# A change to a kernel

A Trainium2 kernel in raw Bass. Each change is traced through the code before it is run; then its result is given, and at the end why.

## The inputs

From the reference program:

~~~python
kernel_name = 'mk_gnn_resnorm_d4_gnn_r32_793c2e'
~~~

The reference program's inputs, by name, type and shape:

~~~text
x: float32 [3125, 256]
src: int32 [53125]
dst: int32 [53125]
edge_attr_32: float32 [53125, 32]
edge_type_3: int32 [53125]
edge_type_8: int32 [53125]
node_type_4: int32 [3125]
L0_gnn_k_linears: float32 [4, 256, 256]
L0_gnn_q_linears: float32 [4, 256, 256]
L0_gnn_v_linears: float32 [4, 256, 256]
L0_gnn_a_linears: float32 [4, 256, 256]
L0_gnn_relation_att: float32 [8, 4, 64, 64]
L0_gnn_relation_msg: float32 [8, 4, 64, 64]
L0_gnn_relation_pri: float32 [8, 4]
L0_gnn_skip: float32 [4]
L1_gnn_W_gc: float32 [256, 256]
L1_gnn_b_gc: float32 [256]
L1_gnn_W_res: float32 [256, 256]
L1_gnn_b_res: float32 [256]
L1_gnn_Wg: float32 [256, 64]
L1_gnn_bg: float32 [64]
L1_gnn_w1: float32 [64, 256, 512]
L1_gnn_b1: float32 [64, 512]
L1_gnn_w2: float32 [64, 512, 256]
L1_gnn_b2: float32 [64, 256]
L1_gnn_gamma: float32 [256]
L1_gnn_beta: float32 [256]
L2_gnn_W: float32 [256, 256]
L2_gnn_b: float32 [256]
L2_gnn_bn_w: float32 [256]
L2_gnn_bn_b: float32 [256]
L3_gnn_weights: float32 [3, 3, 256, 256]
L3_gnn_roots: float32 [3, 256, 256]
L3_gnn_biases: float32 [3, 256]
L3_gnn_edge_w: float32 [32, 256]
L3_gnn_edge_b: float32 [256]
~~~

## The kernel

This version passes the check below. Parts that the changes do not touch are left out, as marked.

~~~python
from contextlib import ExitStack
import concourse.bass as bass
from concourse import mybir
F32 = mybir.dt.float32
BF16 = mybir.dt.bfloat16
I32 = mybir.dt.int32
ALU = mybir.AluOpType
ACT = mybir.ActivationFunctionType
AX = mybir.AxisListType.X
N, E, D = 3125, 53125, 256
P = 125
NODE_TILES = N // P
EDGE_TILES = E // P
RING = 10
SLOTS = -(-(EDGE_TILES + NODE_TILES - 1) // RING) * RING
ROUNDS = SLOTS // RING
# ... lines 17 to 28 stand in the diff
SLOT_C, SLOT_P = 5, SLOTS // 5
BIG = 1e30
LN_EPS = 1e-5
def ds(i, n):
    return bass.ds(i, n)
class Chain:
    def __init__(self, eng, sem):
        self.eng, self.sem, self.base, self.n = eng, sem, 0, 0
    def at(self, base):
        self.base, self.n = base, 0
    def __call__(self, ins):
        self.n += 1
        ins.then_inc(self.sem, 1)
        self.eng.wait_ge(self.sem, self.base + self.n)
# ... lines 43 to 47 left out
    with eng.Fori(1, NODE_TILES // 2) as k:
        body(2 * k + 1, 1, k)
        body(2 * k + 2, 0, k + 1)
def by_slots(eng, body, slots=SLOTS):
    body(0, 0)
    with eng.Fori(1, slots // RING - 1) as i:
        body(i * RING, i)
    body(slots - RING, slots // RING - 1)
def before_end(s, r, ahead, slots=SLOTS):
    return not isinstance(s, int) or s + r + ahead < slots
def col(table, s, n=1):
    return table[:, s:s + n] if isinstance(s, int) else table[:, ds(s, n)]
# ... lines 60 to 71 stand in the diff
                do = Chain(v, dve)
                do(v.memset(c.ones[:, :], 1.0))
                v.wait_ge(made, 2)
                do(v.tensor_copy(c.iota[:, :], iota_i[:, :]))
                do(v.tensor_copy(c.part[:, :], part_i[:, :]))
                do(v.tensor_scalar(c.ident[:, :], c.iota[:, 0:128], c.part[:, :], None, ALU.is_equal))
                do(v.tensor_copy(c.ident16[:, :], c.ident[:, :]))
                do(v.tensor_scalar(c.below[:, :], c.iota[:, 0:128], c.part[:, :], None, ALU.is_gt))
def slot_tables(nc, c):
    with ExitStack() as ctx:
        def sb(name, shape, dt=F32):
            return ctx.enter_context(nc.sbuf_tensor(name, shape, dt))
# ... lines 84 to 98 left out
        load, pool_done, dve = c.sem("edge_loads"), c.sem("slot_iotas"), c.sem("slot_chain")
        blank, ask, mm_done, picked = (c.sem(n) for n in ("neighbours_blank", "table_asked", "table_mm", "picked"))
# ... lines 101 to 104 left out
        with nc.Block() as block:
# ... lines 106 to 123 left out
            def _(pool):
                pool.iota(slot_i[:, :], [[1, WSLOTS]], base=0, channel_multiplier=0).then_inc(pool_done, 1)
                pool.iota(row_i[:, :], [[JP, JC]], base=0, channel_multiplier=1).then_inc(pool_done, 1)
                pool.iota(border_i[:, :], [[1, WINS]], base=0, channel_multiplier=0).then_inc(pool_done, 1)
            @block.vector
            def _(v):
# ... lines 130 to 142 left out
                for turn, (width, tiles, slots, tables) in enumerate(kinds):
# ... lines 144 to 146 left out
                    v.sem_inc(ask, 1)
# ... lines 148 to 151 left out
                    v.sem_inc(ask, 1)
# ... lines 153 to 158 left out
                    v.sem_inc(ask, 1)
# ... lines 160 to 202 left out
                    v.sem_inc(ask, 1)
# ... lines 204 to 220 left out
def project(nc, c):
    with ExitStack() as ctx:
        def sb(name, shape, dt=F32):
            return ctx.enter_context(nc.sbuf_tensor(name, shape, dt))
# ... lines 225 to 231 left out
        load, cleared, dve, xm_ready, proj, proj_out, rel_mm, rel_act, rel_dve, rel_w = (
            c.sem(n) for n in ("proj_loads", "rel_cleared", "proj_chain", "masked_x", "projected", "proj_copied",
                               "related", "related_by_act", "related_by_dve", "rel_weights"))
        stored = [c.sem("kv_stored0"), c.sem("kv_stored1")]
        with nc.Block() as block:
            @block.sync
            def _(sp):
# ... lines 239 to 249 left out
                def body(t, b, uses):
                    sp.wait_ge(rel_act, 4 * t + 4)
                    sp.wait_ge(rel_dve, 4 * t + 4)
                    for k, table in enumerate((c.key_table, c.msg_table)):
                        to = table.rearrange("(r n) d -> n r d", r=RELS)
                        to = to[t * P:(t + 1) * P] if isinstance(t, int) else to[ds(t * P, P)]
                        sp.dma_start(to, stage[:, b, :, k * D:(k + 1) * D]).then_inc(stored[b], 16)
                by_tiles(sp, body)
                sp.wait_ge(stored[0], 32 * 13)
                sp.wait_ge(stored[1], 32 * 12)
            @block.vector
            def _(v):
# ... lines 262 to 270 left out
                v.sem_inc(rel_w, 1)
                def body(t, b, uses):
# ... lines 273 to 280 left out
                    for r in range(1, RELS, 2):
                        v.wait_ge(rel_mm, RELS * t + r + 1)
                        if r == 1 and known(t, 2):
                            v.wait_ge(stored[b], 32 * uses)
# ... lines 285 to 287 left out
            def _(a):
                def body(t, b, uses):
                    a.wait_ge(proj, t + 1)
                    tile = slice(t, t + 1) if isinstance(t, int) else ds(t, 1)
                    a.copy(c.nodes_b[:, tile, :], c.ps[0][0:P, 0:D].unsqueeze(1)).then_inc(proj_out, 1)
# ... lines 293 to 297 left out
                    for r in range(0, RELS, 2):
                        a.wait_ge(rel_mm, RELS * t + r + 1)
                        if r == 0 and known(t, 2):
                            a.wait_ge(stored[b], 32 * uses)
                        a.copy(stage[:, b, r, :], c.ps[3 + r % 4][0:P, :]).then_inc(rel_act, 1)
                by_tiles(a, body)
            @block.tensor
            def _(pe):
                def body(t, b, uses):
# ... lines 307 to 309 left out
                    steps = [(y, k) for y in range(NTYPES) for k in range(KC)]
# ... lines 311 to 333 left out
def gather_rows(pool, rows, ring, ring_used, copied, table, filled, let_go, slots=SLOTS):
    def body(s, i):
        for r in range(RING):
            if r % GROUP == 0:
                pool.wait_ge(copied, RING // GROUP * i + r // GROUP + 1)
                pool.sem_inc(let_go, 1)
            if known(s, 1):
                pool.wait_ge(ring_used, s + r - RING + 1)
                pool.sem_inc(let_go, 1)
            pool.indirect_dma_start(ring[:, r, :], None, table,
                                    bass.IndirectOffsetOnAxis(rows[:, r:r + 1], 0)).then_inc(filled[r], 16)
    by_slots(pool, body, slots)
def copy_rows(a, s, i, r, table, rows, filled, copied):
    if known(s, 1):
# ... lines 348 to 353 stand in the diff
            copy_rows(a, s, i, r, table, rows, filled, copied)
    by_slots(a, body, slots)
def one_hot(v, c, hot, s, r, hot_ready, key=None, columns=P, ahead=0):
    v.tensor_scalar(hot[:, (r + ahead) % RING, :], c.iota[0:P, 0:columns],
                    col(c.dloc if key is None else key, s + r + ahead), None, ALU.is_equal).then_inc(hot_ready, 1)
def attention_scores(nc, c):
    with ExitStack() as ctx:
        def sb(name, shape, dt=F32):
            return ctx.enter_context(nc.sbuf_tensor(name, shape, dt))
        keys = sb("keys", [P, RING, D])
        rows = sb("rows_a", [P, RING], I32)
        hot = sb("hot16", [P, RING, P], BF16)
        hot_t = sb("hot_t", [P, 2, P])
        prod = sb("prod", [P, BUFS, D])
        filled = [c.sem(f"keys_in{r}") for r in range(RING)]
        copied, let_go, hot_ready, turned, hot_t_ready, q_ready, prod_done, scored = (
            c.sem(n) for n in ("rows_copied_a", "pool_seen_a", "hot_ready_a", "turned_a", "hot_t_ready", "q_ready",
                               "prod_done", "scored"))
        with nc.Block() as block:
            @block.gpsimd
            def _(pool):
                gather_rows(pool, rows, keys, prod_done, copied, c.key_table, filled, let_go)
            @block.scalar
            def _(a):
                def body(s, i):
                    for r in range(RING):
                        if r % GROUP == 0:
                            copy_rows(a, s, i, r, c.kv_idx, rows, filled, copied)
                        a.wait_ge(turned, s + r + 1)
                        if known(s, 1) or r >= 2:
                            a.wait_ge(q_ready, s + r - 1)
                        a.copy(hot_t[:, r % 2, :], c.ps[r % 2][:, :].bitcast(BF16)[0:P, 0:P]).then_inc(hot_t_ready, 1)
                by_slots(a, body)
            @block.tensor
            def _(pe):
                def turn(s, r, ahead=0):
                    n = r + ahead
                    pe.wait_ge(hot_ready, s + n + 1)
# ... lines 392 to 395 left out
                def body(s, i):
                    for r in range(RING):
                        t = pe.value_load(col(c.tile_row, s + r), min_val=0, max_val=NODE_TILES - 1)
                        pe.wait_ge(hot_t_ready, s + r + 1)
                        if known(s, 1) or r >= BUFS:
                            pe.wait_ge(prod_done, s + r - BUFS + 1)
# ... lines 402 to 410 left out
            def _(v):
                def score(s, r):
                    v.wait_ge(prod_done, s + r + 1)
# ... lines 414 to 417 left out
                def body(s, i):
                    for r in range(RING):
                        v.wait_ge(q_ready, s + r + 1)
                        v.wait_ge(filled[r], 16 * (i + 1))
                        if known(s, 1) or r >= BUFS:
                            v.wait_ge(scored, s + r - BUFS + 1)
                        v.tensor_tensor(prod[:, r % BUFS, :], keys[:, r, :], c.ps[2 + r % BUFS][0:P, 0:D],
                                        ALU.mult).then_inc(prod_done, 1)
# ... lines 426 to 431 left out
def segment_softmax(nc, c):
    with ExitStack() as ctx:
        def sb(name, shape, dt=F32):
            return ctx.enter_context(nc.sbuf_tensor(name, shape, dt))
        CH = HEADS * SCAN_C
# ... lines 437 to 441 left out
        row = sb("row", [1, 2, CH])
        carry_row = sb("carry_row", [1, CH + 2])
        carry = sb("carry", [CH, 1])
        dve, pe_s, mm_done, out_t, dma_o, dma_i, ready = (
            c.sem(n) for n in ("softmax_chain", "softmax_turned", "softmax_mm", "seq_copied", "seq_stored",
                               "seq_loaded", "seq_ready"))
        n_turn = (HEADS + 2) * SLOT_C
        with nc.Block() as block:
            @block.vector
            def _(v):
# ... lines 452 to 456 left out
                v.sem_inc(ready, 1)
# ... lines 458 to 461 left out
                def scan(src, out, flags, step, at_last):
# ... lines 463 to 466 left out
                    v.sem_inc(ready, 1)
# ... lines 468 to 472 left out
                    mid = carry_row[0:1, 1:CH + 1]
                    do(v.tensor_tensor_scan(mid[:, ::step], row[0:1, 1, ::step], row[0:1, 0, ::step], -BIG,
                                            ALU.add, ALU.max))
                    v.sem_inc(ready, 1)
# ... lines 477 to 482 left out
                v.sem_inc(ready, 1)
                for n in range(HEADS * SLOT_C):
# ... lines 485 to 487 left out
                    v.tensor_tensor(at, at, c.ps[n % 8][0:P, 0:SLOT_P], ALU.subtract).then_inc(out_t, 1)
# ... lines 489 to 535 left out
            def _(a):
                a.wait_ge(out_t, n_turn + HEADS * SLOT_C)
                a.activation(c.edge_cols[:, :, 0:HEADS], c.score[:, :, :], ACT.Exp).then_inc(dma_o, 1)
# ... lines 539 to 543 left out
    to = to_of(t)
    v.tensor_tensor(to, to, part, ALU.add).then_inc(added, 1)
def weighted_messages(nc, c):
    W = D + EXTRA
    LAG = 2
    with ExitStack() as ctx:
        def sb(name, shape, dt=F32):
            return ctx.enter_context(nc.sbuf_tensor(name, shape, dt))
        got = sb("got_b", [P, RING, D])
        rows = sb("rows_b", [P, RING], I32)
        hot = sb("hot_b", [P, RING, P])
        msg = sb("msg_b", [P, BUFS, D])
        filled = [c.sem(f"msgs_in{r}") for r in range(RING)]
        copied, let_go, hot_ready, weighted, summed, added = (
            c.sem(n) for n in ("rows_copied_b", "pool_seen_b", "hot_ready_b", "weighted", "summed_b", "added_b"))
        clear = c.sem("acc_clear_b")
        with nc.Block() as block:
            @block.gpsimd
            def _(pool):
                gather_rows(pool, rows, got, weighted, copied, c.msg_table, filled, let_go)
            @block.scalar
            def _(a):
                copy_all_rows(a, c.kv_idx, rows, filled, copied)
# ... lines 567 to 607 left out
def attention_output(nc, c):
    with ExitStack() as ctx:
        def sb(name, shape, dt=F32):
            return ctx.enter_context(nc.sbuf_tensor(name, shape, dt))
# ... lines 612 to 618 left out
        load, dve, act_s, agg_ready, turned, masked, mixed, out_done = (
            c.sem(n) for n in ("att_loads", "att_chain", "att_act", "agg_ready", "agg_turned", "agg_masked",
                               "agg_mixed", "att_out"))
        with nc.Block() as block:
            @block.sync
            def _(sp):
                sp.dma_start(wa[:, :, :, :], c.wa.rearrange("t (c p) o -> p t c o", p=128)).then_inc(load, 16)
                sp.dma_start(skip[:, :], c.skip.partition_broadcast(P)).then_inc(load, 16)
                sp.dma_start(ntype_i[:, :], c.node_type_cols).then_inc(load, 16)
                sp.dma_start(c.nodes[:, :, :], c.x.rearrange("(t p) d -> p t d", p=P)).then_inc(load, 16)
            @block.scalar
            def _(a):
                a.wait_ge(load, 64)
                a.activation(gate_e[:, :], skip[:, :], ACT.Exp, scale=-1.0).then_inc(act_s, 1)
                a.wait_ge(dve, 2)
                a.activation(c.rdeg[:, :], c.cnt[:, :, 0], ACT.Sqrt).then_inc(act_s, 1)
# ... lines 635 to 674 left out
            def _(pe):
                pe.wait_ge(load, 64)
                def body(t, b, uses):
# ... lines 678 to 687 left out
                    steps = [(y, k) for y in range(NTYPES) for k in range(KC)]
# ... lines 689 to 693 left out
def row_norm(nc, c, name, src, to_dram, scale=None, final=False):
    with ExitStack() as ctx:
        def sb(n, shape, dt=F32):
            return ctx.enter_context(nc.sbuf_tensor(name + n, shape, dt))
        parts, mv = sb("_parts", [P, 2, 6]), sb("_mv", [P, 2, 2])
        mean, rstd = sb("_mean", [P, NODE_TILES]), sb("_rstd", [P, NODE_TILES])
        chain, seen, act_s, rows, stored = (c.sem(name + n) for n in ("_chain", "_seen", "_sqrt", "_rows", "_stored"))
        scaled = sb("_scaled", [P, NODE_TILES, D]) if scale is not None else c.nodes
# ... lines 702 to 728 left out
            def _(a):
                a.wait_ge(chain, 4 * NODE_TILES + 1)
                a.activation(rstd[:, :], rstd[:, :], ACT.Sqrt).then_inc(act_s, 1)
            @block.sync
            def _(sp):
                sp.wait_ge(rows, NODE_TILES * (1 if scale is None else 2))
                sp.dma_start(to_dram.rearrange("(t p) d -> p t d", p=P), scaled[:, :, :]).then_inc(stored, 16)
                sp.wait_ge(stored, 16)
EXPERTS, HIDDEN, TOPK, CAP = 64, 512, 2, 1024
# ... lines 738 to 740 left out
WRING = 4
# ... lines 742 to 748 left out
def out_degrees(nc, c):
    G = 5
    with ExitStack() as ctx:
        def sb(name, shape, dt=F32):
            return ctx.enter_context(nc.sbuf_tensor(name, shape, dt))
        src_i, lo, hi = sb("src_i", [P, EDGE_TILES], I32), sb("src_lo", [P, EDGE_TILES]), sb("src_hi", [P, EDGE_TILES])
        hot_lo, hot_hi = sb("hot_lo", [P, 2, G, P], BF16), sb("hot_hi", [P, 2, G, NODE_TILES], BF16)
        load, chain, hot_ready, counted, act_s = (
# ... lines 757 to 759 left out
            def _(sp):
                sp.dma_start(src_i[:, :], c.src.rearrange("(p k) -> p k", p=P)).then_inc(load, 16)
# ... lines 762 to 786 left out
            def _(a):
                a.wait_ge(chain, NODE_TILES + 3)
                a.activation(c.rout[:, :], c.rout[:, :], ACT.Sqrt).then_inc(act_s, 1)
            @block.tensor
            def _(pe):
                last = EDGE_TILES // G - 1
                def body(g, b, uses):
                    pe.wait_ge(hot_ready, 2 * g + 2)
                    for k in range(G):
                        mm = pe.matmul(c.ps[0][0:P, 0:NODE_TILES], hot_lo[:, b, k, :], hot_hi[:, b, k, :],
                                       start=(isinstance(g, int) and g == 0 and k == 0), stop=True,
                                       skip_group_check=True)
                    mm.then_inc(counted, 1)
                by_ring(pe, body, EDGE_TILES // G, 2)
def graph_sum(nc, c, name, table, acc):
    with ExitStack() as ctx:
        def sb(n, shape, dt=F32):
            return ctx.enter_context(nc.sbuf_tensor(name + n, shape, dt))
        got = sb("_got", [P, RING, D])
        rows = sb("_rows", [P, RING], I32)
        hot = sb("_hot", [P, RING, P])
        filled = [c.sem(f"{name}_in{r}") for r in range(RING)]
        copied, let_go, hot_ready, summed, added, clear = (
            c.sem(name + n) for n in ("_rows_copied", "_pool_seen", "_hot_ready", "_summed", "_added", "_clear"))
        with nc.Block() as block:
            @block.gpsimd
            def _(pool):
                gather_rows(pool, rows, got, summed, copied, table, filled, let_go)
            @block.scalar
            def _(a):
                copy_all_rows(a, c.src_idx, rows, filled, copied)
# ... lines 818 to 845 left out
def conv_and_router(nc, c, acc, x1, logits):
    with ExitStack() as ctx:
        def sb(name, shape, dt=F32):
            return ctx.enter_context(nc.sbuf_tensor(name, shape, dt))
# ... lines 850 to 856 left out
        load, chain, cat_ready, turned, t_ready, conv, x1_ready, x1_turned, x1_t_ready, routed, log_ready = (
            c.sem(n) for n in ("conv_loads", "conv_chain", "conv_cat_ready", "conv_turned", "conv_t_ready", "conv_done",
                               "x1_ready", "x1_turned", "x1_t_ready", "routed", "logits_ready"))
        copied = c.sem("conv_copied")
        with nc.Block() as block:
            @block.sync
            def _(sp):
                for k, a in enumerate((c.W_gc, c.W_res)):
                    sp.dma_start(w[:, k], a.rearrange("(c p) o -> p c o", p=128)).then_inc(load, 16)
                sp.dma_start(wg[:, :, :], c.Wg.rearrange("(c p) o -> p c o", p=128)).then_inc(load, 16)
                sp.dma_start(bias[:, :], c.b_gc.partition_broadcast(P)).then_inc(load, 16)
                sp.dma_start(bias2[:, :], c.b_res.partition_broadcast(P)).then_inc(load, 16)
                sp.dma_start(bg[:, :], c.bg.partition_broadcast(P)).then_inc(load, 16)
# ... lines 870 to 939 left out
def route(nc, c, x1, logits):
    with ExitStack() as ctx:
        def sb(name, shape, dt=F32):
            return ctx.enter_context(nc.sbuf_tensor(name, shape, dt))
        T, X = NODE_TILES, EXPERTS
# ... lines 945 to 947 left out
        both, before, work, run = sb("both", wide), sb("before", wide), sb("work", wide), sb("run", [P, T + 1, X])
        val = [sb("val0", [P, T]), sb("val1", [P, T])]
        idx, base, total = sb("idx", [P, T]), sb("base", [P, X]), sb("total", [P, X])
# ... lines 951 to 978 left out
            def _(a):
                a.wait_ge(run_ready, 1)
                a.activation(gap[:, :], gap[:, :], ACT.Exp).then_inc(act_s, 1)
                def body(t, b, uses):
                    a.wait_ge(pe_s, t + 1)
                    a.copy(flat(before[:, tile_at(t), :]), c.ps[b][0:P, 0:X]).then_inc(pfx, 1)
                by_tiles(a, body)
# ... lines 986 to 1058 left out
def experts(nc, c):
    with ExitStack() as ctx:
        def sb(name, shape, dt=F32):
            return ctx.enter_context(nc.sbuf_tensor(name, shape, dt))
# ... lines 1063 to 1069 left out
        loaded = [c.sem(f"weights_in{b}") for b in range(WRING)]
        turned, xt_ready, up, act_s, down, kept, mask_s, clear, stored, seen = (
            c.sem(n) for n in ("rows_turned", "rows_t_ready", "up_done", "gelu_done", "down_done", "rows_kept",
                               "row_mask_ready", "rows_clear", "expert_rows_stored", "expert_seen"))
        with nc.Block() as block:
            @block.sync
            def _(sp):
# ... lines 1077 to 1088 left out
                sp.dma_start(c.expert_table.rearrange("(j p) d -> p j d", p=P), y[:, :, :]).then_inc(stored, 16)
                sp.wait_ge(stored, 16)
            @block.tensor
            def _(pe):
# ... lines 1093 to 1100 left out
                def body(s, b, uses):
                    pe.wait_ge(loaded[b], 80 * (uses + 1))
# ... lines 1103 to 1121 left out
            def _(a):
                def body(s, b, uses):
                    a.wait_ge(up, s + 1)
                    if known(s, 2):
                        a.wait_ge(down, s - 1)
                    for m in range(HC):
                        a.activation(h[:, b % 2, m, :], c.ps[2 + b % 2][:, m * P:(m + 1) * P], ACT.Gelu,
                                     bias=b1[:, b, m:m + 1]).then_inc(act_s, 1)
                by_ring(a, body, STEPS, WRING)
            @block.vector
            def _(v):
                v.memset(y[:, :, :], 0.0).then_inc(clear, 1)
                v.wait_ge(clear, 1)
# ... lines 1135 to 1154 left out
def combine(nc, c, x1):
    with nc.sbuf_tensor("chosen0", [P, NODE_TILES, D], F32) as y0, nc.sbuf_tensor("chosen1", [P, NODE_TILES, D], F32) as y1:
        G = 5
        got = [c.sem(f"chosen_in{g}") for g in range(NODE_TILES // G)]
        added = c.sem("chosen_added")
        with nc.Block() as block:
            @block.gpsimd
            def _(pool):
                for t in range(NODE_TILES):
                    for k, y in enumerate((y0, y1)):
                        pool.indirect_dma_start(y[:, t, :], None, c.expert_table,
                                                bass.IndirectOffsetOnAxis(c.pos[k][:, t:t + 1], 0)).then_inc(got[t // G], 16)
            @block.vector
            def _(v):
                for t in range(NODE_TILES):
                    if t % G == 0:
                        v.wait_ge(got[t // G], 16 * G * TOPK)
                    for k, y in enumerate((y0, y1)):
                        if t or k:
                            v.wait_ge(added, 2 * t + k)
                        v.scalar_tensor_tensor(out=x1[:, t, :], in0=y[:, t, :], scalar=c.gate[k][:, t:t + 1],
                                               in1=x1[:, t, :], op0=ALU.mult, op1=ALU.add).then_inc(added, 1)
def batch_norm(nc, c, name, y, gamma, beta):
    with ExitStack() as ctx:
        def sb(n, shape, dt=F32):
            return ctx.enter_context(nc.sbuf_tensor(name + n, shape, dt))
        g, be = sb("_gamma", [P, D]), sb("_beta", [P, D])
        mean, rstd = sb("_mean", [P, D]), sb("_rstd", [P, D])
        sq = sb("_sq", [P, NODE_TILES, D])
        load, chain, mm, act_s = (c.sem(name + n) for n in ("_loads", "_chain", "_sums", "_act"))
# ... lines 1185 to 1189 left out
            def _(sp):
                sp.dma_start(g[:, :], gamma.partition_broadcast(P)).then_inc(load, 16)
                sp.dma_start(be[:, :], beta.partition_broadcast(P)).then_inc(load, 16)
            @block.tensor
            def _(pe):
                for k, src in enumerate((y, sq)):
                    if k:
                        pe.wait_ge(act_s, 1)
                    for t in range(NODE_TILES):
                        m = pe.matmul(c.ps[k][0:P, 0:D], c.ones[0:P, 0:P], src[:, t, :], start=(t == 0),
                                      stop=(t == NODE_TILES - 1))
                    m.then_inc(mm, 1)
            @block.scalar
            def _(a):
                a.wait_ge(chain, 2)
                a.activation(sq[:, :, :], y[:, :, :], ACT.Square).then_inc(act_s, 1)
                a.wait_ge(chain, 3)
                a.activation(rstd[:, :], rstd[:, :], ACT.Sqrt).then_inc(act_s, 1)
# ... lines 1208 to 1222 left out
def linear(nc, c, acc, y):
    with ExitStack() as ctx:
        def sb(name, shape, dt=F32):
            return ctx.enter_context(nc.sbuf_tensor(name, shape, dt))
        w, bias = sb("w_lin", [128, KC, D]), sb("lin_bias", [P, D])
        hs, ht = sb("lin_h", [P, 2, D]), sb("lin_ht", [128, 2, KC, P])
        load, ready, turned, t_ready, mixed, out = (
            c.sem(n) for n in ("lin_loads", "lin_h_ready", "lin_turned", "lin_t_ready", "lin_mixed", "lin_out"))
        with nc.Block() as block:
            @block.sync
            def _(sp):
                sp.dma_start(w[:, :, :], c.w_linT.rearrange("(c p) o -> p c o", p=128)).then_inc(load, 16)
                sp.dma_start(bias[:, :], c.b_lin.partition_broadcast(P)).then_inc(load, 16)
# ... lines 1236 to 1251 left out
            def _(a):
                def body(t, b, uses):
                    a.wait_ge(turned, t + 1)
                    if known(t, 2):
                        a.wait_ge(mixed, t - 1)
                    a.copy(ht[:, b], c.ps[b][:, 0:KC * P].rearrange("p (c n) -> p c n", n=P)).then_inc(t_ready, 1)
                by_tiles(a, body)
            @block.tensor
            def _(pe):
                pe.wait_ge(load, 32)
                def body(t, b, uses):
                    pe.wait_ge(ready, t + 1)
                    if known(t, 2):
                        pe.wait_ge(t_ready, t - 1)
                    for k in range(KC):
                        mm = pe.transpose(c.ps[b][:, k * P:(k + 1) * P], hs[:, b, k * 128:(k + 1) * 128], c.ident[0:P, 0:P])
                    mm.then_inc(turned, 1)
                    pe.wait_ge(t_ready, t + 1)
                    if known(t, 2):
                        pe.wait_ge(out, t - 1)
                    for k in range(KC):
# ... lines 1273 to 1294 stand in the diff
            def _(pool):
# ... lines 1296 to 1321 stand in the diff
                def scale(s, r, i, ahead=0):
                    n = r + ahead
# ... lines 1324 to 1330 stand in the diff
                        if before_end(s, r, EW - 1, WSLOTS):
                            scale(s, r, i, EW - 1)
                        pe.wait_ge(msg_ready, s + r + 1)
                        pe.wait_ge(hot_ready, s + r + 1)
                        if known(s, 1) or r >= 2:
                            pe.wait_ge(added, s + r - 1)
                        for k in range(KC):
# ... lines 1338 to 1351 stand in the diff
                    add_sum(v, c, s, n, c.win_row, WIN * (WINS - 1), summed, added, lambda t: acc[:, :, ds(t, WIN)],
                            c.ps[6 + n % 2][:, 0:KC * COLS].rearrange("p (g n) -> p g n", n=WIN))
                    if before_end(s, n, RING, WSLOTS):
                        one_hot(v, c, hot, s, n, hot_ready, c.win_key, COLS, RING)
                def body(s, i):
                    for r in range(RING):
                        v.wait_ge(scaled, s + r + 1)
                        v.wait_ge(filled[r], 16 * (i + 1))
                        if known(s, 1) or r >= BUFS:
                            v.wait_ge(msg_ready, s + r - BUFS + 1)
                        v.tensor_tensor(prod[:, r % BUFS, :], got[:, r, :], c.ps[r % EW][0:P, 0:D],
                                        ALU.mult).then_inc(prod_done, 1)
                        if known(s, 1) or r >= LAG:
# ... lines 1365 to 1370 left out
def relation_mix(nc, c, name, layer, acc, x_table):
    R = REL3 + 1
    with ExitStack() as ctx:
        def sb(n, shape, dt=F32):
            return ctx.enter_context(nc.sbuf_tensor(name + n, shape, dt))
# ... lines 1376 to 1378 left out
        load, agg_ready, turned, t_ready, mixed, chain, out, stored = (
            c.sem(name + n) for n in ("_loads", "_agg_ready", "_turned", "_t_ready", "_mixed", "_sum_chain", "_out",
                                      "_stored"))
        with nc.Block() as block:
            @block.sync
            def _(sp):
                sp.dma_start(w[:, 0:REL3], c.weights[layer].rearrange("r (c p) o -> p r c o", p=128)).then_inc(load, 16)
                sp.dma_start(w[:, REL3], c.roots[layer].rearrange("(c p) o -> p c o", p=128)).then_inc(load, 16)
                sp.dma_start(bias[:, :], c.biases[layer].partition_broadcast(P)).then_inc(load, 16)
                if x_table is not None:
                    sp.wait_ge(out, NODE_TILES)
                    sp.dma_start(x_table.rearrange("(t p) d -> p t d", p=P), c.nodes[:, :, :]).then_inc(stored, 16)
                    sp.wait_ge(stored, 16)
            @block.scalar
            def _(a):
                def body(t, b, uses):
                    at = slice(t * P, (t + 1) * P) if isinstance(t, int) else ds(t * P, P)
                    if known(t, 2):
                        a.wait_ge(mixed, t - 1)
                    a.copy(xs[:, b, :], flat(c.nodes[:, tile_at(t), :])).then_inc(agg_ready, 1)
                    a.copy(agg[:, b], acc[:, :, at]).then_inc(agg_ready, 1)
                by_tiles(a, body)
# ... lines 1401 to 1426 left out
            def _(v):
# ... lines 1428 to 1433 left out
                def last(t, b):
                    do.at(R * t)
                    v.wait_ge(mixed, t + 1)
                    part = bias[:, :]
                    for r in range(REL3):
# ... lines 1439 to 1441 left out
                        part = out_s[:, b, :]
# ... lines 1443 to 1449 left out
                    turn(t, b)
                    if known(t, 1):
                        last(t - 1, 1 - b)
                by_tiles(v, body)
                last(NODE_TILES - 1, (NODE_TILES - 1) % 2)
def program(nc, c):
    outer = ExitStack()
    with outer:
        c.in_use = []
        def sem(name):
            c.in_use.append(nc.alloc_semaphore(name))
            return c.in_use[-1]
# ... lines 1462 to 1468 stand in the diff
        c.ones = outer.enter_context(nc.sbuf_tensor("ones", [128, 128], F32))
        c.below = outer.enter_context(nc.sbuf_tensor("below", [128, 128], F32))
        c.tile_row = outer.enter_context(nc.sbuf_tensor("tile_row", [1, SLOTS], I32))
        c.edge_row = None
        c.win_row = outer.enter_context(nc.sbuf_tensor("win_row", [1, WSLOTS], I32))
        c.win_edge_row = outer.enter_context(nc.sbuf_tensor("win_edge_row", [1, WSLOTS], I32))
        c.win_key = outer.enter_context(nc.sbuf_tensor("win_key", [P, WSLOTS], F32))
        c.win_src = outer.enter_context(nc.sbuf_tensor("win_src", [P, WSLOTS], I32))
        c.dloc = outer.enter_context(nc.sbuf_tensor("dloc", [P, SLOTS], F32))
        c.src_idx = outer.enter_context(nc.sbuf_tensor("src_idx", [P, SLOTS], I32))
        c.cnt = outer.enter_context(nc.sbuf_tensor("cnt", [P, NODE_TILES, 1 + REL3], F32))
        c.rdeg = outer.enter_context(nc.sbuf_tensor("rdeg", [P, NODE_TILES], F32))
        c.nodes = outer.enter_context(nc.sbuf_tensor("nodes", [P, NODE_TILES, D], F32))
        c.nodes_b = outer.enter_context(nc.sbuf_tensor("nodes_b", [P, NODE_TILES, D], F32))
        c.key_table = nc.dram_tensor("key_table", (RELS * N, D), F32, kind="Internal").ap()
        c.msg_table = nc.dram_tensor("msg_table", (RELS * N, D), F32, kind="Internal").ap()
        c.seq_dram = nc.dram_tensor("seq_dram", (HEADS + 2, SLOTS, P), F32, kind="Internal").ap()
        c.max_dram = nc.dram_tensor("max_dram", (HEADS, SLOTS, P), F32, kind="Internal").ap()
# ... lines 1487 to 1492 stand in the diff
        with ExitStack() as layer0:
            c.kv_idx = layer0.enter_context(nc.sbuf_tensor("kv_idx", [P, SLOTS], I32))
            c.valid = layer0.enter_context(nc.sbuf_tensor("valid", [P, SLOTS], F32))
            c.starts = layer0.enter_context(nc.sbuf_tensor("starts", [P, SLOTS], F32))
            c.ends = layer0.enter_context(nc.sbuf_tensor("ends", [P, SLOTS], F32))
            c.edge_cols = layer0.enter_context(nc.sbuf_tensor("edge_cols", [P, SLOTS, EXTRA], F32))
            c.type_row = layer0.enter_context(nc.sbuf_tensor("type_row", [128, N], I32))
            slot_tables(nc, c)
            project(nc, c)
            c.score = layer0.enter_context(nc.sbuf_tensor("score", [P, SLOTS, HEADS], F32))
            attention_scores(nc, c)
            segment_softmax(nc, c)
# ... lines 1505 to 1509 left out
        with ExitStack() as layer1:
            x1 = c.nodes_b
            logits = layer1.enter_context(nc.sbuf_tensor("logits", [P, NODE_TILES, EXPERTS], F32))
            with nc.sbuf_tensor("acc1", [P, NODE_TILES, D], F32) as acc:
# ... lines 1514 to 1518 left out
            c.step_expert = layer1.enter_context(nc.sbuf_tensor("step_expert", [P, STEPS], F32))
            c.step_rows = layer1.enter_context(nc.sbuf_tensor("step_rows", [1, 2, STEPS], I32))
            route(nc, c, x1, logits)
            experts(nc, c)
            combine(nc, c, x1)
            batch_norm(nc, c, "bn1", x1, c.gamma, c.beta)
        row_norm(nc, c, "norm1", c.nodes_b, c.x_table[1])
        clear_semaphores(nc, c)
        with nc.sbuf_tensor("acc2", [P, NODE_TILES, D], F32) as acc:
            graph_sum(nc, c, "sum2", c.x_table[1], acc)
            linear(nc, c, acc, c.nodes_b)
        batch_norm(nc, c, "bn2", c.nodes_b, c.bn_w, c.bn_b)
# ... lines 1531 to 1536 stand in the diff
                relation_mix(nc, c, f"mix{layer}", layer, acc, c.x_table[3 + layer] if layer < 2 else None)
        add_input(nc, c)
        row_norm(nc, c, "norm3", c.nodes_b, c.out)
def clear_semaphores(nc, c):
    nc.all_engine_barrier()
    nc.clear_and_free_semaphores(c.in_use)
    c.in_use.clear()
    nc.all_engine_barrier()
def keep_input(nc, c):
    done = c.sem("input_kept")
    with nc.Block() as block:
        @block.vector
        def _(v):
            v.tensor_copy(c.nodes_b[:, :, :], c.nodes[:, :, :]).then_inc(done, 1)
def add_input(nc, c):
    done = c.sem("input_added")
    with nc.Block() as block:
        @block.vector
        def _(v):
            v.tensor_tensor(c.nodes_b[:, :, :], c.nodes_b[:, :, :], c.nodes[:, :, :], ALU.add).then_inc(done, 1)
# ... lines 1557 to 1591 left out
~~~

## The check

Each version is built for the chip and then run in the instruction-level simulator with its race detector on. The run must end, and the outputs must be finite and agree with the reference within bounds. A version can fail by a data race, a semaphore race, a deadlock, NaN or inf, wrong values, a read of memory that it has not written, or a refusal by the build. The simulator fills memory that was never written with NaN and refuses most reads of bytes that still belong to an earlier tile.

## Change 1, to the kernel above

~~~diff
--- before.py
+++ after.py
@@ -17,12 +17,14 @@
 GROUP = 2
 BUFS = RING // 2
 AHEAD = 2
-WIN, WINS = 50, -(-N // 50)
+WIN, WINS = 42, -(-N // 42)
+IOTA = max(128, 3 * WIN)
 WSLOTS = -(-(EDGE_TILES + WINS - 1) // RING) * RING
 JC, JP = 5, EDGE_TILES // 5
 KC = D // 128
 HEADS, DK = 4, 64
 NTYPES, RELS, REL3 = 4, 8, 3
+ATTRS = 32
 EXTRA = 8
 SCAN_C = 25
 SCAN_S = SLOTS // SCAN_C
@@ -60,12 +62,12 @@
 class Core:
     pass
 def constants(nc, c):
-    with nc.sbuf_tensor("iota_i", [128, REL3 * WIN], I32) as iota_i, nc.sbuf_tensor("part_i", [128, 1], I32) as part_i:
+    with nc.sbuf_tensor("iota_i", [128, IOTA], I32) as iota_i, nc.sbuf_tensor("part_i", [128, 1], I32) as part_i:
         made, dve = c.sem("iota_made"), c.sem("const_chain")
         with nc.Block() as block:
             @block.gpsimd
             def _(pool):
-                pool.iota(iota_i[:, :], [[1, REL3 * WIN]], base=0, channel_multiplier=0).then_inc(made, 1)
+                pool.iota(iota_i[:, :], [[1, IOTA]], base=0, channel_multiplier=0).then_inc(made, 1)
                 pool.iota(part_i[:, :], [[0, 1]], base=0, channel_multiplier=1).then_inc(made, 1)
             @block.vector
             def _(v):
@@ -348,6 +350,12 @@
         for k in range(GROUP):
             a.wait_ge(filled[r + k], 16 * i)
     a.copy(rows[:, r:r + GROUP], col(table, s + r, GROUP)).then_inc(copied, 1)
+def copy_first_rows(a, table, rows, filled, copied):
+    for r in range(0, RING, GROUP):
+        copy_rows(a, 0, 0, r, table, rows, filled, copied)
+def copy_next_rows(a, s, i, r, table, rows, filled, copied, slots=SLOTS):
+    if r % GROUP == GROUP - 1 and before_end(s, r, RING, slots):
+        copy_rows(a, s + RING, i + 1, r - GROUP + 1, table, rows, filled, copied)
 def copy_all_rows(a, table, rows, filled, copied, slots=SLOTS):
     def body(s, i):
         for r in range(0, RING, GROUP):
@@ -1273,22 +1281,105 @@
                         mm = pe.matmul(c.ps[2 + b][0:P, 0:D], ht[:, b, k, :], w[:, k, :], start=(k == 0), stop=(k == KC - 1))
                     mm.then_inc(mixed, 1)
                 by_tiles(pe, body)
+PARTS = 3
+def split_edge_product(nc, c):
+    G, H = 5, 2
+    T, K = EDGE_TILES // G, ATTRS // H
+    steps = [(g, h) for g in range(G) for h in range(H)]
+    with ExitStack() as ctx:
+        def sb(name, shape, dt=F32):
+            return ctx.enter_context(nc.sbuf_tensor(name, shape, dt))
+        a = sb("attr_in", [T, 2, K, P])
+        parts = sb("attr_split", [T, 2, PARTS, K, 2, P], BF16)
+        w, w_parts = sb("edge_w_in", [ATTRS + 1, D]), sb("edge_w_split", [ATTRS + 1, PARTS, D], BF16)
+        loaded = [c.sem(f"attr_loaded{b}") for b in range(2)]
+        stored = [c.sem(f"attr_stored{b}") for b in range(2)]
+        w_load, w_chain, w_done, w_put, high, rest, mid, low, copies = (
+            c.sem(n) for n in ("edge_w_loads", "edge_w_chain", "edge_w_done", "edge_w_put", "attr_high", "attr_rest",
+                               "attr_mid", "attr_low", "attr_copies"))
+        with nc.Block() as block:
+            @block.sync
+            def _(sp):
+                def fetch(n):
+                    g, h = steps[n]
+                    sp.dma_start(a[:, n % 2], c.attrT[g * T:(g + 1) * T, h * K:(h + 1) * K, :])\
+                        .then_inc(loaded[n % 2], 16)
+                sp.dma_start(w[0:ATTRS, :], c.edge_w).then_inc(w_load, 16)
+                sp.dma_start(w[ATTRS:ATTRS + 1, :], c.edge_b).then_inc(w_load, 16)
+                fetch(0)
+                fetch(1)
+                for n, (g, h) in enumerate(steps):
+                    sp.wait_ge(low, n + 1)
+                    if n + 2 < len(steps):
+                        fetch(n + 2)
+                    sp.wait_ge(copies, 3 * (n + 1))
+                    sp.dma_start(c.attr_parts[g * T:(g + 1) * T].rearrange("j (q k) b e -> j q (k b e)", q=PARTS)
+                                 [:, :, h * K * 2 * P:(h + 1) * K * 2 * P],
+                                 parts[:, n % 2].rearrange("j q k b e -> j q (k b e)")).then_inc(stored[n % 2], 16)
+                sp.wait_ge(w_done, 1)
+                for row, b, part in ((0, 0, 0), (1, 0, 1), (2, 0, 2), (0, 1, 0), (1, 1, 1), (2, 1, 0)):
+                    sp.dma_start(c.ew_parts[row * ATTRS:(row + 1) * ATTRS, b, :], w_parts[0:ATTRS, part, :])\
+                        .then_inc(w_put, 16)
+                for q in range(PARTS):
+                    row = PARTS * ATTRS + q
+                    sp.dma_start(c.ew_parts[row:row + 1, 0, :], w_parts[ATTRS:ATTRS + 1, q, :]).then_inc(w_put, 16)
+                sp.wait_ge(w_put, 16 * (2 * PARTS + PARTS))
+                for b in range(2):
+                    sp.wait_ge(stored[b], 16 * (len(steps) // 2))
+            @block.scalar
+            def _(act):
+                for n in range(len(steps) + 1):
+                    if n < len(steps):
+                        act.wait_ge(loaded[n % 2], 16 * (n // 2 + 1))
+                        if n >= 2:
+                            act.wait_ge(stored[n % 2], 16 * (n // 2))
+                        act.copy(parts[:, n % 2, 0, :, 0, :], a[:, n % 2]).then_inc(high, 1)
+                        act.wait_ge(high, n + 1)
+                        act.copy(parts[:, n % 2, 1, :, 0, :], parts[:, n % 2, 0, :, 0, :]).then_inc(copies, 1)
+                    if n >= 1:
+                        act.wait_ge(rest, n)
+                        act.copy(parts[:, (n - 1) % 2, 0, :, 1, :], a[:, (n - 1) % 2]).then_inc(mid, 1)
+            @block.gpsimd
+            def _(pool):
+                for n in range(len(steps)):
+                    pool.wait_ge(high, n + 1)
+                    pool.tensor_copy(parts[:, n % 2, 2, :, 0, :], parts[:, n % 2, 0, :, 0, :]).then_inc(copies, 1)
+            @block.vector
+            def _(v):
+                do = Chain(v, w_chain)
+                v.wait_ge(w_load, 32)
+                do(v.tensor_copy(w_parts[:, 0, :], w[:, :]))
+                do(v.tensor_tensor(w[:, :], w[:, :], w_parts[:, 0, :], ALU.subtract))
+                do(v.tensor_copy(w_parts[:, 1, :], w[:, :]))
+                do(v.tensor_tensor(w_parts[:, 2, :], w[:, :], w_parts[:, 1, :], ALU.subtract))
+                v.sem_inc(w_done, 1)
+                for n in range(len(steps) + 1):
+                    if n < len(steps):
+                        v.wait_ge(high, n + 1)
+                        v.tensor_tensor(a[:, n % 2], a[:, n % 2], parts[:, n % 2, 0, :, 0, :], ALU.subtract)\
+                            .then_inc(rest, 1)
+                    if n >= 1:
+                        b = (n - 1) % 2
+                        v.wait_ge(mid, n)
+                        v.tensor_tensor(parts[:, b, 2, :, 1, :], a[:, b], parts[:, b, 0, :, 1, :], ALU.subtract)\
+                            .then_inc(low, 1)
+                        v.tensor_copy(parts[:, b, 1, :, 1, :], parts[:, b, 0, :, 1, :]).then_inc(copies, 1)
 def relation_pass(nc, c, name, table, acc):
-    ATTRS, COLS, LAG, EW = 32, REL3 * WIN, 2, BUFS
+    COLS, LAG, EW = REL3 * WIN, 2, BUFS
+    K = PARTS * ATTRS
     with ExitStack() as ctx:
         def sb(n, shape, dt=F32):
             return ctx.enter_context(nc.sbuf_tensor(name + n, shape, dt))
         got = sb("_got", [P, RING, D])
         rows = sb("_rows", [P, RING], I32)
         hot = sb("_hot", [P, RING, COLS])
-        attr = sb("_attr", [ATTRS + 1, RING, P])
-        ew = sb("_ew", [ATTRS + 1, D])
+        attr = sb("_attr", [K + PARTS, RING, 2, P], BF16)
         prod = sb("_prod", [P, BUFS, D])
         msg = sb("_msg", [P, BUFS, D])
         filled = [c.sem(f"{name}_in{r}") for r in range(RING)]
         attr_in = [c.sem(f"{name}_attr_in{r}") for r in range(RING)]
-        (load, copied, let_go, hot_ready, scaled, prod_done, msg_ready, summed, added, clear) = (
-            c.sem(name + n) for n in ("_loads", "_rows_copied", "_pool_seen", "_hot_ready", "_edge_scale", "_prod_done",
+        (copied, let_go, hot_ready, scaled, prod_done, msg_ready, summed, added, clear) = (
+            c.sem(name + n) for n in ("_rows_copied", "_pool_seen", "_hot_ready", "_edge_scale", "_prod_done",
                                       "_msg_ready", "_summed", "_added", "_clear"))
         with nc.Block() as block:
             @block.gpsimd
@@ -1296,26 +1387,24 @@
                 gather_rows(pool, rows, got, prod_done, copied, table, filled, let_go, WSLOTS)
             @block.sync
             def _(sp):
-                sp.dma_start(ew[0:ATTRS, :], c.edge_w).then_inc(load, 16)
-                sp.dma_start(ew[ATTRS:ATTRS + 1, :], c.edge_b).then_inc(load, 16)
                 def body(s, i):
                     for r in range(RING):
                         j = sp.value_load(col(c.win_edge_row, s + r), min_val=0, max_val=EDGE_TILES - 1)
                         if known(s, 1):
                             sp.wait_ge(scaled, s + r - RING + 1)
-                        sp.dma_start(attr[0:ATTRS, r, :], c.attrT[ds(j, 1)].rearrange("a k e -> (a k) e"))\
+                        sp.dma_start(attr[0:K, r], c.attr_parts[ds(j, 1)].rearrange("a k b e -> (a k) b e"))\
                             .then_inc(attr_in[r], 16)
                 by_slots(sp, body, WSLOTS)
             @block.scalar
             def _(a):
                 def body(s, i):
                     for r in range(RING):
-                        if r % GROUP == 0:
-                            copy_rows(a, s, i, r, c.win_src, rows, filled, copied)
                         a.wait_ge(prod_done, s + r + 1)
                         if known(s, 1) or r >= BUFS:
                             a.wait_ge(summed, s + r - BUFS + 1)
                         a.activation(msg[:, r % BUFS, :], prod[:, r % BUFS, :], ACT.Relu).then_inc(msg_ready, 1)
+                        copy_next_rows(a, s, i, r, c.win_src, rows, filled, copied, WSLOTS)
+                copy_first_rows(a, c.win_src, rows, filled, copied)
                 by_slots(a, body, WSLOTS)
             @block.tensor
             def _(pe):
@@ -1324,7 +1413,9 @@
                     pe.wait_ge(attr_in[n % RING], 16 * (i + n // RING + 1))
                     if known(s, 1) or n >= EW:
                         pe.wait_ge(prod_done, s + n - EW + 1)
-                    pe.matmul(c.ps[n % EW][0:P, 0:D], attr[:, n % RING, :], ew[:, :], start=True,
+                    pe.matmul(c.ps[n % EW][0:P, 0:D], attr[:, n % RING, 0, :], c.ew_parts[:, 0, :], start=True,
+                              stop=False)
+                    pe.matmul(c.ps[n % EW][0:P, 0:D], attr[0:K, n % RING, 1, :], c.ew_parts[0:K, 1, :], start=False,
                               stop=True).then_inc(scaled, 1)
                 def body(s, i):
                     for r in range(RING):
@@ -1338,14 +1429,13 @@
                             mm = pe.matmul(c.ps[6 + r % 2][:, k * COLS:(k + 1) * COLS],
                                            msg[:, r % BUFS, k * 128:(k + 1) * 128], hot[:, r, :], start=True, stop=True)
                         mm.then_inc(summed, 1)
-                pe.wait_ge(load, 32)
                 pe.wait_ge(clear, 2)
                 for r in range(EW - 1):
                     scale(0, r, 0)
                 by_slots(pe, body, WSLOTS)
             @block.vector
             def _(v):
-                v.memset(attr[ATTRS:ATTRS + 1, :, :], 1.0).then_inc(clear, 1)
+                v.memset(attr[K:K + PARTS, :, 0, :], 1.0).then_inc(clear, 1)
                 v.memset(acc[:, :, :], 0.0).then_inc(clear, 1)
                 v.wait_ge(clear, 2)
                 def add(s, n):
@@ -1462,7 +1552,7 @@
         c.sem = sem
         c.pair = [outer.enter_context(nc.psum_tensor(f"banks{k}", [128, 1024], F32)) for k in range(4)]
         c.ps = [c.pair[k // 2][:, k % 2 * 512:(k % 2 + 1) * 512] for k in range(8)]
-        c.iota = outer.enter_context(nc.sbuf_tensor("iota", [128, REL3 * WIN], F32))
+        c.iota = outer.enter_context(nc.sbuf_tensor("iota", [128, IOTA], F32))
         c.part = outer.enter_context(nc.sbuf_tensor("part", [128, 1], F32))
         c.ident = outer.enter_context(nc.sbuf_tensor("ident", [128, 128], F32))
         c.ident16 = outer.enter_context(nc.sbuf_tensor("ident16", [128, 128], BF16))
@@ -1487,6 +1577,7 @@
         c.x_table = [nc.dram_tensor(f"x_table{k}", (N, D), F32, kind="Internal").ap() for k in range(5)]
         c.row_table = nc.dram_tensor("row_table", (N * TOPK, D), F32, kind="Internal").ap()
         c.expert_table = nc.dram_tensor("expert_table", (N * TOPK, D), F32, kind="Internal").ap()
+        c.attr_parts = nc.dram_tensor("attr_parts", (EDGE_TILES, PARTS * ATTRS, 2, P), BF16, kind="Internal").ap()
         c.rout = outer.enter_context(nc.sbuf_tensor("rout", [P, NODE_TILES], F32))
         constants(nc, c)
         out_degrees(nc, c)
@@ -1531,6 +1622,8 @@
         row_norm(nc, c, "norm2", c.nodes_b, c.x_table[2])
         clear_semaphores(nc, c)
         keep_input(nc, c)
+        c.ew_parts = outer.enter_context(nc.sbuf_tensor("ew_parts", [PARTS * (ATTRS + 1), 2, D], BF16))
+        split_edge_product(nc, c)
         for layer in range(3):
             with nc.sbuf_tensor(f"acc3_{layer}", [128, KC * REL3, WIN * WINS], F32) as acc:
                 relation_pass(nc, c, f"rel{layer}", c.x_table[2 + layer], acc)
~~~

### Trace

1. Hunks in order.
- Constants: `WIN` 50 to 42, new `IOTA`, `ATTRS = 32`.
- `constants`: `iota_i` and its iota become 128 wide.
- New helpers `copy_first_rows` and `copy_next_rows`.
- New function `split_edge_product`: buffers `a`, `parts`, `w`, `w_parts`; semaphores `loaded`, `stored`, `w_load`, `w_chain`, `w_done`, `w_put`, `high`, `rest`, `mid`, `low`, `copies`; DRAM `c.attr_parts`; SBUF `c.ew_parts`.
- `relation_pass`: `attr` becomes bf16 [99, 10, 2, 125]; `ew` and `load` go; two matmuls per slot into `c.ps[n % EW]`; row copies move behind the activation; the memset covers partitions 96 to 98.
- `program`: `c.iota` width, `attr_parts`, `ew_parts`, and the call.

2. Sizes. WINS = ceil(3125/42) = 75, and 42*75 = 3150 as 50*63 was. WSLOTS = ceil(499/10)*10 = 500. IOTA = max(128, 126) = 128, which serves `c.iota[:, 0:128]` and COLS = 126. The largest window start is 42*74 = 3108, and 3108+42 = 3150 fits `acc`. PSUM takes 2*126 = 252 columns, viewed as 6 groups of 42, matching KC*REL3 = 6. The omitted part of `slot_tables` that uses WSLOTS and WINS cannot be checked.

3. Space. `attr` stays 10*2*125*2 = 5000 bytes per partition; `ew` (1024) is replaced by `ew_parts` (1024). The split's temporaries take 16000 + 48000 + 1024 + 1536 bytes, before the 75600-byte `acc3` exists. Growth is no concern.

4. Are the split and its layout numerically right? T = 85, K = 16. The DRAM slice becomes [85, 3, 8000], cut to 4000 columns by `h`; the source is [85, 3, 16*2*125 = 4000]. Side b=0 holds high three times against w parts 0, 1, 2. Side b=1 holds mid, mid, low against parts 0, 1, 0. The bias rows 96 to 98 meet ones on side 0 only, and the second matmul uses `attr[0:K, ...]`. Six products of a three-way split are formed, so the values are sound if the data arrives.

5. Are the weights written before use? The vector `Chain` waits after each of four operations, then `v.sem_inc(w_done, 1)`. Nine DMAs add 144 to `w_put`, and SP waits for 16*9 = 144, the whole total. `ew_parts[96:99, 1, :]` stays unwritten but no matmul reads it.

6. Buffer `a`. Step 0's fetch fills `a[:, 0]`; the next fetch there follows `sp.wait_ge(low, 1)`. The low subtraction follows mid, which follows rest, and all readers of `a[:, 0]` lie in that chain. `loaded[0]` has its second DMA only after the first was awaited. This reuse closes.

7. Can the split deadlock? At n=2 act waits `stored[0] >= 16`. That store needs low(0), issued in vector trip 1 after high(1) and mid(0); act issues both in its trip 1, and rest(0) comes from vector trip 0. No cycle: at a middle n=5 the same offsets hold, and at n=10 only mid and low of step 9 remain.

8. Does the `copies` count identify step n's three copies? Three engines raise it:
- act: `act.copy(parts[:, n % 2, 1, :, 0, :], ...).then_inc(copies, 1)`
- pool: `pool.tensor_copy(parts[:, n % 2, 2, :, 0, :], ...).then_inc(copies, 1)`
- vector: `v.tensor_copy(parts[:, b, 1, :, 1, :], ...).then_inc(copies, 1)`

SP at n=0 waits `low >= 1`, then `copies >= 3`. The intended contributors are act0, pool0 and v0.

9. By hand for n=0. Act trip 0 does high0 and copy act0. Act trip 1 waits `loaded[1] >= 16`; it does high1, copy act1, then, behind its wait for `rest >= 1`, mid0. Mid0 stands behind act1 in ScalarE's strict FIFO queue. Vector trip 1 waits high 2, does rest1, waits mid 1, does low0, then v0. So when `low` reaches 1, act1 has already had its turn in front of mid0. Pool0 and pool1 need only high 1 and high 2. `copies` is then 4 with act0, act1, pool0, pool1, or 3 if pool1 lags. The wait for 3 is met with v0 still outstanding.

10. Does `sp.wait_ge(low, n + 1)` cover v0? No: low0's increment belongs to the instruction in front of v0, and v0 signals nothing but `copies`. If pool0 lags instead, act0, act1 and v0 make 3 while pool0 is missing. Different increments can therefore meet the same wait, and it never names which copies are done.

11. What follows from it? The store reads all of `parts[:, 0]`, including `[1, :, 1, :]`, which v0 may be writing, so a data race stands directly behind the wait. A middle trip, n=4: the target is 15; steps 0 to 3 give 12, and act4, pool4, act5 give 15 before v4. At n=9 the target 30 is the full total and is sound. Trips 0 to 8 are all open to it.

12. Remaining places. In `relation_pass`, `copy_next_rows` at r=1 copies rows 0 and 1 for slot s+10, waiting `filled[0]` and `filled[1]` at 16*(i+1); the pool's gathers of the present round reach that. At s=490, 490+1+10 < 500 is false, so no surplus copy is issued; `copy_first_rows` covers the first ten. The line of `copy_rows` that waits on `let_go` is left out.

13. `attr[0:K, r]` is refilled after `scaled >= s + r - 9`, raised by the second matmul, and TensorE matmuls complete in order. The pair opens with `start=True` and continues with `start=False` on the same bank and the same 125 partitions, so the bits are set for accumulation. `pe.wait_ge(clear, 2)` covers the ones rows. Operands are bf16 in SBUF with fp32 output in PSUM; pool touches no PSUM. The rest of this pass closes.

14. Weighing. The one fault found is the shared counter `copies`: its first wait, for 3, can be met by act1 or pool1 in place of v0 or pool0. The ambiguous wait comes before the DMA that would read unfinished bytes, so a semaphore race is the expected first report. A data race on `parts` against the store is the close second. Wrong values would come only behind those.

Verdict before the run: it fails with a semaphore race (chance of passing: 7 in 100).

### Result

The version failed with a semaphore race.

~~~text
SemaphoreRace: SP (I-10121) waits for semaphore $113 attr_copies >= 3, which can be met by Pool (I-10242) (incremented it to 2) and also by DVE (I-10279) (incremented it to 5): on hardware the wait may pass after either.
~~~

## Trying a fix

Step 9 found it: `attr_copies >= 3` is SP's first wait on `copies`. Pool's increment to 2 and DVE's to 5 share that count, so ScalarE or Pool running ahead can stand in for DVE. One counter per engine makes each wait name step n's copy.

~~~diff
--- before.py
+++ after.py
@@ -1295,7 +1295,7 @@
         loaded = [c.sem(f"attr_loaded{b}") for b in range(2)]
         stored = [c.sem(f"attr_stored{b}") for b in range(2)]
-        w_load, w_chain, w_done, w_put, high, rest, mid, low, copies = (
+        w_load, w_chain, w_done, w_put, high, rest, mid, low, act_copied, pool_copied, dve_copied = (
             c.sem(n) for n in ("edge_w_loads", "edge_w_chain", "edge_w_done", "edge_w_put", "attr_high", "attr_rest",
-                               "attr_mid", "attr_low", "attr_copies"))
+                               "attr_mid", "attr_low", "attr_act_copied", "attr_pool_copied", "attr_dve_copied"))
         with nc.Block() as block:
             @block.sync
@@ -1313,5 +1313,7 @@
                     if n + 2 < len(steps):
                         fetch(n + 2)
-                    sp.wait_ge(copies, 3 * (n + 1))
+                    sp.wait_ge(act_copied, n + 1)
+                    sp.wait_ge(pool_copied, n + 1)
+                    sp.wait_ge(dve_copied, n + 1)
                     sp.dma_start(c.attr_parts[g * T:(g + 1) * T].rearrange("j (q k) b e -> j q (k b e)", q=PARTS)
                                  [:, :, h * K * 2 * P:(h + 1) * K * 2 * P],
@@ -1336,5 +1338,5 @@
                         act.copy(parts[:, n % 2, 0, :, 0, :], a[:, n % 2]).then_inc(high, 1)
                         act.wait_ge(high, n + 1)
-                        act.copy(parts[:, n % 2, 1, :, 0, :], parts[:, n % 2, 0, :, 0, :]).then_inc(copies, 1)
+                        act.copy(parts[:, n % 2, 1, :, 0, :], parts[:, n % 2, 0, :, 0, :]).then_inc(act_copied, 1)
                     if n >= 1:
                         act.wait_ge(rest, n)
@@ -1344,5 +1346,5 @@
                 for n in range(len(steps)):
                     pool.wait_ge(high, n + 1)
-                    pool.tensor_copy(parts[:, n % 2, 2, :, 0, :], parts[:, n % 2, 0, :, 0, :]).then_inc(copies, 1)
+                    pool.tensor_copy(parts[:, n % 2, 2, :, 0, :], parts[:, n % 2, 0, :, 0, :]).then_inc(pool_copied, 1)
             @block.vector
             def _(v):
@@ -1364,5 +1366,5 @@
                         v.tensor_tensor(parts[:, b, 2, :, 1, :], a[:, b], parts[:, b, 0, :, 1, :], ALU.subtract)\
                             .then_inc(low, 1)
-                        v.tensor_copy(parts[:, b, 1, :, 1, :], parts[:, b, 0, :, 1, :]).then_inc(copies, 1)
+                        v.tensor_copy(parts[:, b, 1, :, 1, :], parts[:, b, 0, :, 1, :]).then_inc(dve_copied, 1)
 def relation_pass(nc, c, name, table, acc):
     COLS, LAG, EW = REL3 * WIN, 2, BUFS
~~~

Each new counter has one engine raising it once per step, so `n + 1` names that step's copy, and the store then follows all three. Later writes to the same half of `parts` follow `stored`. Two more semaphores are allocated after a clearing, where room is likely. No wait cycle is added. The remaining risk is a second fault in `relation_pass`, which the first run never reached; its printed waits close, so a pass is expected. Chance of passing: 85 in 100.

The patched version passed the check.

The pass confirms that one counter per engine closes the ambiguous wait. The patch cures the fault, since SP's store now follows all three copies of its step; the patched version was not run on a chip. It costs two semaphores and adds no wait between the three copying engines. The pass also bears out the forecast on `relation_pass`, though only for the whole version, not for each hunk alone.

## Why change 1 failed

The message says that the wait for 3 may pass after Pool's increment or after DVE's. A wait for at least a count is safe only if each increment that it did not count, and that could stand in for one that it counted, is ordered after the wait or after the increments that it counted; the increments of step 1's copies by ScalarE and Pool add 1 like the counted ones and are ordered after neither. Before the change there was no split and no such counter: each slot's attributes came straight from `c.attrT`, with one `attr_in[r]` per ring slot.

A run on a chip could go wrong: the count can reach 3 while VectorE's or Pool's step 0 copy is unfinished, and the DMA would then store unfinished bytes of `parts` to `attr_parts`. That outcome is not run.

The trace in hindsight. The forecast was right. Steps 8 to 10 decided it.

Two statements are false. Step 12 says that a line of `copy_rows` waiting on `let_go` is left out. The kernel and the diff together print the whole of `copy_rows`; it is not passed `let_go` and waits only on `filled`. Step 7 says that at n=10 "only mid and low of step 9 remain"; VectorE's copy of step 9, which raises `copies`, remains too. Neither touches the verdict.

The data race of step 11 is not named by the message, and the patched version removes it with the same three waits. The pass also settles step 2, which rested on left-out lines of `slot_tables`.

To carry over. Where several engines or DMAs raise one semaphore, list for each wait the increments that it counts and those that it does not, the next step's included; if one that it does not count could stand in for one that it counts, and is ordered neither after the wait nor after those that it counts, the count does not say which work is done.
